# A change to a kernel

A Trainium2 kernel in raw Bass. Each change is traced through the code before it is run; then its result is given, and at the end why.

## The inputs

From the reference program:

~~~python
kernel_name = 'mk_gnn_ffn_d2_gnn_r8_4e29ac'
~~~

The reference program's inputs, by name, type and shape:

~~~text
x: float32 [1250, 512]
src: int32 [41250]
dst: int32 [41250]
edge_weight: float32 [41250]
L0_gnn_W: float32 [512, 512]
L0_ffn_ln1_g: float32 [512]
L0_ffn_ln1_b: float32 [512]
L0_ffn_wq: float32 [512, 512]
L0_ffn_wk: float32 [512, 512]
L0_ffn_wv: float32 [512, 512]
L0_ffn_wo: float32 [512, 512]
L0_ffn_ln2_g: float32 [512]
L0_ffn_ln2_b: float32 [512]
L0_ffn_wr: float32 [512, 64]
L0_ffn_w1: float32 [64, 512, 256]
L0_ffn_b1: float32 [64, 256]
L0_ffn_w2: float32 [64, 256, 512]
L0_ffn_b2: float32 [64, 512]
L1_gnn_W_l: float32 [512, 512]
L1_gnn_b_l: float32 [512]
L1_gnn_W_r: float32 [512, 512]
L1_gnn_gamma: float32 [512]
L1_gnn_beta: float32 [512]
L1_ffn_Wr: float32 [512, 8]
L1_ffn_W1: float32 [8, 512, 256]
L1_ffn_b1: float32 [8, 256]
L1_ffn_W2: float32 [8, 256, 512]
L1_ffn_b2: float32 [8, 512]
~~~

## The kernel

This version passes the check below. Parts that the changes do not touch are left out, as marked.

~~~python
from contextlib import ExitStack
import concourse.bass as bass
from concourse import mybir
F32 = mybir.dt.float32
BF16 = mybir.dt.bfloat16
I16 = mybir.dt.int16
U16 = mybir.dt.uint16
I32 = mybir.dt.int32
U32 = mybir.dt.uint32
ALU = mybir.AluOpType
ACT = mybir.ActivationFunctionType
AX = mybir.AxisListType
N = 1250
D = 512
P = 125
NT = N // P
# ... lines 17 to 19 left out
CHUNKS = [(0, 417), (417, 417), (834, 416)]
EDGES = 41250
EC = 125
# ... lines 23 to 32 stand in the diff
TOP = 2
E0, F0 = 64, 256
CAP = 2 * (N * TOP // E0)
E1, F1 = 8, 256
BR = 128
NB = (N * TOP + E1 * (BR - 1)) // BR
BLOCKS = -(-N // BR)
# ... lines 40 to 42 left out
class Chain:
    def __init__(self, engine, semaphore, at):
        self.engine, self.semaphore, self.at = engine, semaphore, at
    def __call__(self, instruction):
        self.at[0] += 1
        instruction.then_inc(self.semaphore, 1)
        self.engine.wait_ge(self.semaphore, self.at[0])
class Carve:
    def __init__(self, region, start=0):
        self.region, self.at = region, start
# ... lines 53 to 81 left out
def row_moments(dve, link, T, rows, t, var_ready):
    link(dve.bn_stats(T.stats[:], rows[:, t, :]))
    link(dve.bn_aggr(T.moments[:, t, :], T.stats[:]))
    dve.tensor_scalar(T.spread[:, t:t + 1], T.moments[:, t, 1:2], EPS, None, ALU.add).then_inc(var_ready, 1)
def row_roots(act, T, var_ready, std_ready, base=0):
    for t in range(NT):
        act.wait_ge(var_ready, base + t + 1)
        act.activation(T.std[:, t:t + 1], T.spread[:, t:t + 1], ACT.Sqrt).then_inc(std_ready, 1)
def normalize(dve, link, T, out, rows, t, gain=None, shift=None):
# ... lines 91 to 94 left out
    link(dve.scalar_tensor_tensor(out=out[:, t, :], in0=rows[:, t, :], scalar=T.moments[:, t, 0:1], in1=gain,
                                  op0=ALU.subtract, op1=ALU.mult))
# ... lines 97 to 102 left out
def constants(nc, T, S, A):
    with nc.Block() as block:
        @block.gpsimd
        def _(pool):
            pool.memset(T.ident[:], 0.0).then_inc(S.const_pool, 1)
            pool.memset(T.before[:], 1.0).then_inc(S.const_pool, 1)
            pool.wait_ge(S.const_pool, 2)
            pool.affine_select(out=T.ident[:], in_=T.ident[:], compare_op=ALU.not_equal, fill=1.0, base=0,
                               pattern=[[-1, 128]], channel_multiplier=1)
            pool.affine_select(out=T.before[:], in_=T.before[:], compare_op=ALU.is_gt, fill=0.0, base=0,
# ... lines 113 to 121 stand in the diff
            pool.iota(T.token_id[:], [[P, NT]], base=0, channel_multiplier=1, **exact)
# ... lines 123 to 130 stand in the diff
        def _(sp):
            sp.dma_start(T.x[0:120], A.x.rearrange("(t p) d -> p t d", t=NT)[0:120]).then_inc(S.x_loaded, 16)
            sp.dma_start(T.x[120:P], A.x.rearrange("(t p) d -> p t d", t=NT)[120:P]).then_inc(S.x_loaded, 16)
            sp.dma_start(T.w_a, A.L0_gnn_W.rearrange("(k p) n -> p k n", k=KD)).then_inc(S.w0_loaded, 16)
            sp.dma_start(T.dst_i, A.dst.rearrange("(p j e) -> p j e", j=CJ, e=EC)).then_inc(S.edges_loaded, 16)
            sp.dma_start(T.src_i, A.src.rearrange("(p j e) -> p j e", j=CJ, e=EC)).then_inc(S.edges_loaded, 16)
            sp.dma_start(T.wgt, A.edge_weight.rearrange("(p j e) -> p j e", j=CJ, e=EC)).then_inc(S.edges_loaded, 16)
            sp.dma_start(T.w_b, A.L0_ffn_wq.rearrange("(k p) n -> p k n", k=KD)).then_inc(S.wq_loaded, 16)
            for i, v in enumerate((A.L0_ffn_ln1_g, A.L0_ffn_ln1_b, A.L0_ffn_ln2_g, A.L0_ffn_ln2_b)):
                sp.dma_start(T.affine[:, i, :], v.rearrange("(o d) -> o d", o=1).to_broadcast([P, D]))\
# ... lines 141 to 146 stand in the diff
            dve.wait_ge(S.x_loaded, 32)
            for t in range(NT):
                row_moments(dve, link, T, T.x, t, S.z_var)
            for t in range(NT):
                dve.wait_ge(S.z_std, t + 1)
                normalize(dve, link, T, T.rows_a, T.x, t).then_inc(S.z_rows, 1)
        @block.scalar
        def _(act):
            row_roots(act, T, S.z_var, S.z_std)
            copy_transposed(act, T, T.feats, S, 0)
            for t in range(NT):
                act.wait_ge(S.z_done, t + 1)
                act.activation(T.rows_a[:, t, :], T.ps[:P, t % 8, :], ACT.Copy).then_inc(S.z_copied, 1)
        @block.tensor
        def _(pe):
# ... lines 162 to 164 left out
            for t in range(NT):
                if t >= 8:
                    pe.wait_ge(S.z_copied, t - 7)
                for k in range(KD):
                    last = pe.matmul(T.ps[:P, t % 8, :], T.feats[:, k, t * P:(t + 1) * P], T.w_a[:, k, :],
# ... lines 170 to 204 stand in the diff
            link = Chain(dve, S.dve_chain, T.dve_at)
            dve.wait_ge(S.edges_loaded, 48)
            dve.tensor_copy(T.dst_f, T.dst_i)
            link(dve.tensor_copy(T.src_f, T.src_i))
            link(dve.tensor_scalar(T.hi_f, T.src_f, float(P), None, ALU.is_ge))
# ... lines 210 to 316 stand in the diff
    link(last)
    dve.tensor_tensor(T.gap[:], T.top[:, :, 1], T.top[:, :, 0], ALU.subtract).then_inc(gap_ready, 1)
    for t in range(NT):
        last = dve.max_index(T.top_i[:, t, :], T.top[:, t, :], T.logits[:, t, 0:experts])
    link(last)
    link(dve.tensor_copy(T.expert[:], T.top_i[:, :, 0:TOP]))
    which = T.expert_iota[:, 0:experts].unsqueeze(1).to_broadcast([P, NT, experts])
    for j in range(TOP):
        last = dve.tensor_tensor(T.onehot[:, j, :, 0:experts], which,
                                 T.expert[:, :, j].unsqueeze(2).to_broadcast([P, NT, experts]), ALU.is_equal)
    link(last)
    dve.tensor_tensor(T.onehot[:, TOP, :, 0:experts], T.onehot[:, 0, :, 0:experts], T.onehot[:, 1, :, 0:experts],
                      ALU.add).then_inc(chosen, 1)
# ... lines 330 to 338 left out
        last = pe.matmul(out, T.before[:], T.onehot[:, TOP, t, 0:experts], start=(t == 0), stop=True)
# ... lines 340 to 352 left out
        last = dve.tensor_tensor(T.gate_rows[:, :, 0:experts], T.gate_rows[:, :, 0:experts], T.picked[:, :, 0:experts], ALU.add)
# ... lines 354 to 362 left out
def first_convolution(nc, T, S, A):
    with nc.Block() as block:
        @block.sync
        def _(sp):
            sp.dma_start(T.w_a, A.L0_ffn_wk.rearrange("(k p) n -> p k n", k=KD)).then_inc(S.wk_loaded, 16)
        @block.tensor
        def _(pe):
            for t in range(NT):
                if t >= 8:
                    pe.wait_ge(S.agg_used, t - 7)
                for k in range(NT):
                    last = pe.matmul(T.ps[:P, t % 8, :], T.at[:, k, t * P:(t + 1) * P], T.rows_a[:, k, :],
                                     start=(k == 0), stop=(k == NT - 1))
                last.then_inc(S.agg_done, 1)
            pe.wait_ge(S.agg_used, NT)
            transpose_rows(pe, T, T.rows_c, S.attn_rows, S, 1)
        @block.vector
        def _(dve):
            link = Chain(dve, S.dve_chain, T.dve_at)
            def residual(t):
                dve.wait_ge(S.agg_done, t + 1)
                dve.scalar_tensor_tensor(out=T.x[:, t, :], in0=T.ps[:P, t % 8, :], scalar=0.0, in1=T.x[:, t, :],
                                         op0=ALU.max, op1=ALU.add).then_inc(S.agg_used, 1)
# ... lines 386 to 399 left out
        def _(act):
            for t in range(NT):
                for half in range(2):
                    act.wait_ge(S.xf_var, 2 * t + half + 1)
                    act.activation(T.std[:, t:t + 1], T.spread[:, t:t + 1], ACT.Sqrt).then_inc(S.xf_std, 1)
            copy_transposed(act, T, T.feats, S, 1)
def projections(nc, T, S, A):
    with nc.Block() as block:
        @block.sync
        def _(sp):
            sp.dma_start(T.w_v, A.L0_ffn_wv.rearrange("(k p) n -> p k n", k=KD)).then_inc(S.wv_loaded, 16)
# ... lines 411 to 433 left out
        def _(act):
            j = 0
            for out in (T.qt, T.kt):
                for m in range(KD):
                    for c0, n in CHUNKS:
                        act.wait_ge(S.proj_done, j + 1)
                        act.activation(out[:, m, c0:c0 + n], T.ps[:, j % 8, 0:n], ACT.Copy).then_inc(S.proj_copied, 1)
                        j += 1
            for t in range(NT):
                act.wait_ge(S.proj_done, j + 1)
                act.activation(T.v[:, t, :], T.ps[:P, j % 8, :], ACT.Copy).then_inc(S.proj_copied, 1)
                j += 1
def attention(nc, T, S, A):
    steps = [(h, t) for h in range(NH) for t in range(NT)]
    LAST = N - CHUNKS[0][1]
# ... lines 449 to 452 left out
    with nc.Block() as block:
        @block.sync
        def _(sp):
            sp.dma_start(T.w_b, A.L0_ffn_wo.rearrange("(k p) n -> p k n", k=KD)).then_inc(S.wo_loaded, 16)
            sp.dma_start(T.w_r, A.L0_ffn_wr.rearrange("(k p) e -> p k e", k=KD)).then_inc(S.wr_loaded, 16)
# ... lines 458 to 494 left out
        def _(act):
            for n in range(len(steps)):
# ... lines 497 to 503 left out
                act.activation(T.probs[:, n % 2, 2 * CW:N], T.ps[:P, s + 2, twice:CW],
                               ACT.Exp, bias=T.neg_max[:, n % 4:n % 4 + 1], scale=SCALE,
                               accum_out=T.sums[:, n % 4, 1:2]).then_inc(S.exp_done, 1)
        @block.vector
        def _(dve):
# ... lines 509 to 515 left out
            def output(n):
# ... lines 517 to 521 left out
                dve.tensor_scalar(T.o[:, t, h * DH:(h + 1) * DH], T.ps[:P, 6, 0:DH],
                                  T.total[:, n % 2:n % 2 + 1], None, ALU.mult).then_inc(S.out_copied, 1)
# ... lines 524 to 536 left out
def first_router(nc, T, S, A):
    with nc.Block() as block:
# ... lines 539 to 582 left out
        def _(dve):
# ... lines 584 to 599 left out
            keep, at, last = T.keep, T.address, T.scratch
# ... lines 601 to 613 left out
        def _(sp):
            sp.dma_start(A.table0.rearrange("(c e) o -> c (e o)", e=E0), T.zero_ids[:CAP, :]).then_inc(S.table0_clear, 16)
            sp.wait_ge(S.x2_rows, NT)
            sp.dma_start(A.rows0.rearrange("(t p) d -> p t d", t=NT), T.rows_a).then_inc(S.rows0_stored, 16)
            sp.wait_ge(S.table0_filled, 16 * NT * TOP)
            sp.dma_start(T.ids[:CAP, 0:E0], A.table0.rearrange("(c e) o -> c (e o)", e=E0)).then_inc(S.ids0_loaded, 16)
            sp.wait_ge(S.ids0_loaded, 16)
            sp.wait_ge(S.rows0_stored, 16)
        @block.gpsimd
        def _(pool):
            pool.wait_ge(S.table0_clear, 16)
            pool.wait_ge(S.addresses_ready, 1)
            fill_table(pool, T, A.table0, CAP * E0, S.table0_filled)
# ... lines 627 to 629 left out
def gather_rows(pool, T, rows, slots, parts, count, ids_ready, turned, loaded):
    def column(q, r):
        pool.tensor_copy(T.ex_ids[:parts, r % 4:r % 4 + 1], T.ids[:parts, bass.ds(q * 4 + r, 1)]).then_inc(ids_ready, 1)
    def gather(q, r, last=False):
# ... lines 634 to 649 left out
def first_experts(nc, T, S, A):
# ... lines 651 to 663 left out
    with nc.Block() as block:
# ... lines 665 to 681 left out
        def _(pool):
            gather_rows(pool, T, A.rows0, T.ex, CAP, E0, S.ex_ids_ready, S.ex_turned, S.ex_loaded)
        @block.tensor
        def _(pe):
# ... lines 686 to 709 left out
            def step(q, r):
                hidden(q, r)
                if not isinstance(q, int) or WS * q + r > 0:
                    output(q, r - 1)
                if not is_last(q, r):
                    turn(q, r + 1)
# ... lines 716 to 723 left out
        def _(act):
# ... lines 725 to 733 left out
            def step(q, r):
                wait_count(act, S.eh_done, q, WS, r + 1)
                wait_count(act, S.ey_done, q, WS, r - 1)
                for f in range(FK):
                    last = act.activation(T.eh[:, r % 2, f, :], T.ps[:, 2 + r % 2, f * CAP:(f + 1) * CAP],
                                          ACT.Gelu_apprx_tanh, bias=T.eb1[:, f, bass.ds(q * WS + r, 1)])
                last.then_inc(S.eh_ready, 1)
                if not isinstance(q, int) or WS * q + r > 0:
                    store(q, r - 1)
# ... lines 743 to 747 left out
        def _(dve):
# ... lines 749 to 757 left out
            def step(q, r):
                if not isinstance(q, int) or WS * q + r > 0:
                    output(q, r - 1)
                if not is_last(q, r):
                    turned(q, r + 1)
# ... lines 763 to 765 left out
def second_convolution(nc, T, S, A):
    with nc.Block() as block:
        @block.gpsimd
        def _(pool):
            for t in range(NT):
                for j, rows in enumerate((T.rows_a, T.rows_c)):
                    pool.indirect_dma_start(rows[:, t, :], None, A.y0.rearrange("e c d -> (e c) d"),
                                            bass.IndirectOffsetOnAxis(ap=T.row_i[:, t, j:j + 1], axis=0))\
                        .then_inc(S.y_gathered[t], 16)
        @block.sync
        def _(sp):
            sp.dma_start(T.b2_rows, A.L0_ffn_b2).then_inc(S.b2_loaded, 16)
            sp.dma_start(T.w_a, A.L1_gnn_W_l.rearrange("(m p) n -> p m n", m=KD)).then_inc(S.wl_loaded, 16)
            sp.dma_start(T.w_b, A.L1_gnn_W_r.rearrange("(m p) n -> p m n", m=KD)).then_inc(S.wl_loaded, 16)
# ... lines 780 to 834 left out
        def _(act):
# ... lines 836 to 852 left out
            for m in range(KD):
                act.activation(T.conv[:, m, :], T.conv[:, m, :], ACT.Identity, bias=T.bn_shift[:, m:m + 1],
                               scale=T.bn_scale[:, m:m + 1]).then_inc(S.conv_normed, 1)
        @block.vector
        def _(dve):
# ... lines 858 to 894 left out
            for t in range(NT):
                dve.wait_ge(S.conv_turned, t + 1)
                dve.tensor_tensor(T.x[:, t, :], T.ps[:P, t % 8, :], T.x[:, t, :], ALU.add).then_inc(S.conv_added, 1)
def second_router(nc, T, S, A):
    with nc.Block() as block:
# ... lines 900 to 947 left out
        def _(dve):
# ... lines 949 to 971 left out
            within, row, at = T.keep, T.scratch, T.address
# ... lines 973 to 984 left out
            dve.tensor_copy(T.address_i[:], at[:]).then_inc(S.addresses_ready, 1)
# ... lines 986 to 989 left out
        def _(pool):
            pool.wait_ge(S.table1_clear, 16)
            pool.wait_ge(S.addresses_ready, 2)
            fill_table(pool, T, A.table1, BR * NB, S.table1_filled)
def second_experts(nc, T, S, A):
# ... lines 995 to 1011 left out
    with nc.Block() as block:
        @block.gpsimd
        def _(pool):
            gather_rows(pool, T, A.rows1, T.rx, BR, NB, S.rx_ids_ready, S.rx_turned, S.rx_loaded)
        @block.tensor
        def _(pe):
# ... lines 1018 to 1047 left out
            def step(q, r):
                if not is_first(q, r):
                    turn_hidden(q, r - 1)
                hidden(q, r)
                if not is_first(q, r):
                    output(q, r - 1)
                if not is_last(q, r):
                    turn(q, r + 1)
# ... lines 1056 to 1061 left out
        def _(act):
# ... lines 1063 to 1075 left out
            def step(q, r):
                if not is_first(q, r):
                    turned(q, r - 1)
                hidden(q, r)
                if not is_first(q, r):
                    store(q, r - 1)
# ... lines 1082 to 1088 left out
        def _(dve):
# ... lines 1090 to 1093 left out
            def hidden(q, r):
# ... lines 1095 to 1097 left out
                dve.tensor_tensor(T.rh_sum[:, r % 2, :], T.ps[:, 2 + r % 2, 0:F1],
                                  T.b1_of[:, bass.ds(e, 1), :].rearrange("p o f -> p (o f)"), ALU.add).then_inc(S.rh_summed, 1)
# ... lines 1100 to 1103 left out
            def step(q, r):
                hidden(q, r)
                if not is_first(q, r):
                    output(q, r - 1)
                if not is_last(q, r):
                    turned(q, r + 1)
# ... lines 1110 to 1113 left out
def finish(nc, T, S, A):
    with nc.Block() as block:
        @block.gpsimd
        def _(pool):
            for t in range(NT):
                for j, rows in enumerate((T.rows_a, T.rows_d)):
                    pool.indirect_dma_start(rows[:, t, :], None, A.y1.rearrange("b c d -> (b c) d"),
                                            bass.IndirectOffsetOnAxis(ap=T.row_i[:, t, j:j + 1], axis=0))\
                        .then_inc(S.y_gathered[t], 16)
        @block.tensor
        def _(pe):
            pe.wait_ge(S.b21_loaded, 16)
            for t in range(NT):
                if t >= 8:
                    pe.wait_ge(S.out_ready, t - 7)
                pe.matmul(T.ps[:P, t % 8, :], T.gates_t1[:, t * P:(t + 1) * P], T.b2_rows1, start=True, stop=True)\
                  .then_inc(S.bias1_done, 1)
        @block.vector
        def _(dve):
            link = Chain(dve, S.dve_chain, T.dve_at)
            for t in range(NT):
                dve.wait_ge(S.y_gathered[t], 64)
                dve.wait_ge(S.bias1_done, t + 1)
                for j, rows in enumerate((T.rows_a, T.rows_d)):
                    link(dve.scalar_tensor_tensor(out=T.x[:, t, :], in0=rows[:, t, :], scalar=T.gate[:, t, j:j + 1],
                                                  in1=T.x[:, t, :], op0=ALU.mult, op1=ALU.add))
                dve.tensor_tensor(T.x[:, t, :], T.ps[:P, t % 8, :], T.x[:, t, :], ALU.add).then_inc(S.out_ready, 1)
        @block.sync
        def _(sp):
            for t in range(NT):
                sp.wait_ge(S.out_ready, t + 1)
                for p0, p1 in ((0, 120), (120, P)):
                    sp.dma_start(A.out[t * P + p0:t * P + p1], T.x[p0:p1, t, :]).then_inc(S.out_stored, 16)
            sp.wait_ge(S.out_stored, 32 * NT)
def semaphores_by_name(semaphores):
    S = Named()
    S.tiles_copied, S.tiles_turned = semaphores("tiles_copied tiles_turned")
    S.const_pool, S.x_loaded, S.w0_loaded = semaphores("const_pool x_loaded w0_loaded")
# ... lines 1152 to 1164 stand in the diff
    S.wo_loaded, S.wr_loaded, S.exp_done = semaphores("wo_loaded wr_loaded exp_done")
    S.scores_done, S.out_copied, S.probs_copied = semaphores("scores_done out_copied probs_copied")
    S.probs_turned, S.values_done, S.max_ready = semaphores("probs_turned values_done max_ready")
    S.wo_used, S.wo_done, S.x2_rows = semaphores("wo_used wo_done x2_rows")
    S.logits_done, S.chosen, S.counted = semaphores("logits_done chosen counted")
    S.gates_ready, S.gates_turned, S.x2_var = semaphores("gates_ready gates_turned x2_var")
    S.x2_std, S.logits_ready, S.gap_ready = semaphores("x2_std logits_ready gap_ready")
    S.gap_exp, S.gates_t_ready, S.addresses_ready = semaphores("gap_exp gates_t_ready addresses_ready")
    S.rows_ready, S.table0_clear, S.rows0_stored = semaphores("rows_ready table0_clear rows0_stored")
    S.table0_filled, S.ids0_loaded = semaphores("table0_filled ids0_loaded")
    S.columns_loaded, S.ey_done, S.ex_ids_ready = semaphores("columns_loaded ey_done ex_ids_ready")
    S.ex_turned, S.ex_turned_copied, S.eh_ready = semaphores("ex_turned ex_turned_copied eh_ready")
    S.eh_done, S.ey_copied, S.columns_turned = semaphores("eh_done ey_copied columns_turned")
    S.eb1_ready, S.b2_loaded, S.wl_loaded = semaphores("eb1_ready b2_loaded wl_loaded")
    S.wl_turned, S.wl_copied, S.moe_added = semaphores("wl_turned wl_copied moe_added")
    S.bias_done, S.conv_rows, S.ct_ready = semaphores("bias_done conv_rows ct_ready")
    S.degrees_done, S.means_ready, S.sums_done = semaphores("degrees_done means_ready sums_done")
    S.conv_relu, S.conv_done, S.conv_normed = semaphores("conv_relu conv_done conv_normed")
    S.conv_added, S.conv_turned, S.conv_var = semaphores("conv_added conv_turned conv_var")
    S.conv_std, S.bn_var, S.bn_root = semaphores("conv_std bn_var bn_root")
    [S.bn_ready] = semaphores("bn_ready")
    S.ew_loaded = semaphores(" ".join(f"ew_loaded{i}" for i in range(4)))
    S.ex_loaded = semaphores(" ".join(f"ex_loaded{i}" for i in range(2)))
    S.ey_stored = semaphores(" ".join(f"ey_stored{i}" for i in range(2)))
    S.y_gathered = semaphores(" ".join(f"y_gathered{i}" for i in range(NT)))
    S.table1_clear, S.wr1_loaded, S.b21_loaded = semaphores("table1_clear wr1_loaded b21_loaded")
    S.f_rows, S.rows1_stored, S.w12_loaded = semaphores("f_rows rows1_stored w12_loaded")
    S.b11_loaded, S.table1_filled, S.ids1_loaded = semaphores("b11_loaded table1_filled ids1_loaded")
    S.logits1_done, S.f_var, S.f_std = semaphores("logits1_done f_var f_std")
    S.logits1_ready, S.rx_ids_ready, S.rx_turned = semaphores("logits1_ready rx_ids_ready rx_turned")
    S.rx_copied, S.rh_summed, S.rh_done = semaphores("rx_copied rh_summed rh_done")
    S.rh_ready, S.rh_copied, S.rh_turned = semaphores("rh_ready rh_copied rh_turned")
    S.ry_copied, S.ry_done, S.out_ready = semaphores("ry_copied ry_done out_ready")
    S.bias1_done, S.out_stored = semaphores("bias1_done out_stored")
    S.rx_loaded = semaphores(" ".join(f"rx_loaded{i}" for i in range(2)))
    S.ry_stored = semaphores(" ".join(f"ry_stored{i}" for i in range(2)))
    return S
def program(nc, A):
    with ExitStack() as stack:
        def sbuf(name, shape, dtype=F32):
            return stack.enter_context(nc.sbuf_tensor("b_" + name, shape, dtype))[:]
        def semaphores(names):
            return [stack.enter_context(nc.semaphore(name)) for name in names.split()]
        S = semaphores_by_name(semaphores)
# ... lines 1209 to 1212 left out
        A.rows1 = nc.dram_tensor("rows1", [N, D], F32).ap()
        A.y1 = nc.dram_tensor("y1", [NB, BR, D], F32).ap()
        T = Named()
        T.dve_at = [0]
        T.ps = stack.enter_context(nc.psum_tensor("ps", [128, 8, 512], F32))
        T.x = sbuf("x", [P, NT, D])
        T.ident = sbuf("ident", [128, 128])
# ... lines 1220 to 1226 stand in the diff
        T.token_id = sbuf("token_id", [P, NT], I32)
        T.zero_ids = sbuf("zero_ids", [128, E0], I32)
        T.ids = sbuf("ids", [128, E0], I32)
        T.ex_ids = sbuf("ex_ids", [128, 4], I32)
        T.stats = sbuf("stats", [P, 6])
        T.moments = sbuf("moments", [P, NT, 2])
        T.spread, T.std, T.rstd, T.gap = (sbuf(n, [P, NT]) for n in ("spread", "std", "rstd", "gap"))
        T.row_max, T.neg_max = (sbuf(n, [P, 4]) for n in ("row_max", "neg_max"))
        T.sums = sbuf("sums", [P, 4, 2])
        T.total = sbuf("total", [P, 2])
        T.top = sbuf("top", [P, NT, 8])
        T.top_i = sbuf("top_i", [P, NT, 8], U32)
        T.expert, T.gate, T.position, T.keep, T.address, T.scratch = (
            sbuf(n, [P, NT, TOP]) for n in ("expert", "gate", "position", "keep", "address", "scratch"))
        T.address_i, T.row_i = (sbuf(n, [P, NT, TOP], I32) for n in ("address_i", "row_i"))
        T.feature_rows = sbuf("feature_rows", [3 * KD, 128])
        T.feature = sbuf("feature", [128, 3, KD])
        T.bn_parts = sbuf("bn_parts", [128, KD, 3, 6])
        T.bn_moments = sbuf("bn_moments", [128, KD, 2])
# ... lines 1246 to 1257 stand in the diff
        T.block_expert_f = sbuf("block_expert_f", [BR, NB])
        T.block_expert = sbuf("block_expert", [BR, NB], I32)
        w_a, w_b = (sbuf(n, [128, KD, D]) for n in ("w_a", "w_b"))
        affine = sbuf("affine", [P, 4 * D])
        r1, r2, r5, r6 = (sbuf(n, [128, NT * D]) for n in ("r1", "r2", "r5", "r6"))
        r34 = sbuf("r34", [128, NT * N + NT * N // 2])
        T.w_a, T.w_b = w_a, w_b
        T.rows_a, T.rows_b, T.rows_c, T.rows_d = (rows_of(r) for r in (r1, r5, r6, r2))
        T.feats = feats_of(r2)
        T.at = r34[:P, 0:NT * N].rearrange("p (k n) -> p k n", k=NT)
        T.ct = r34[:P, NT * N:].bitcast(U16).rearrange("p (k n) -> p k n", k=NT)
        cut = Carve(r5)
# ... lines 1270 to 1285 stand in the diff
        adjacency(nc, T, S, A)
        first_convolution(nc, T, S, A)
        cut = Carve(r34[:, 0:NT * N])
        T.qt, T.kt = (cut(128, KD * N).rearrange("p (k n) -> p k n", k=KD) for _ in range(2))
        T.probs = cut(P, 2 * N).rearrange("p (s n) -> p s n", s=2)
        T.w_v = r6[:, 0:KD * D].rearrange("p (k d) -> p k d", k=KD)
        T.probs_t = r6[:P, 0:2 * N].rearrange("p (s n) -> p s n", s=2)
        T.v, T.o, T.ot = rows_of(r1), rows_of(r2), feats_of(r6)
# ... lines 1294 to 1300 left out
        T.gates_t, T.b2_rows = affine[:E0, 0:N], affine[:E0, N:N + D]
        first_router(nc, T, S, A)
        cut = Carve(r34[:, 0:NT * N])
        T.ew1 = cut(128, 4 * KD * F0).rearrange("p (s k f) -> p s k f", s=4, k=KD)
        T.ew2 = cut(128, 4 * F0 // 128 * D).rearrange("p (s k n) -> p s k n", s=4, k=F0 // 128)
        T.ex = cut(128, 2 * D).rearrange("p (s d) -> p s d", s=2)
        T.ex_t = cut(128, 2 * KD * CAP).rearrange("p (s k c) -> p s k c", s=2, k=KD)
        T.eh = cut(128, 2 * F0 // 128 * CAP).rearrange("p (s f c) -> p s f c", s=2, f=F0 // 128)
        T.ey = cut(128, 2 * D).rearrange("p (s d) -> p s d", s=2)
        T.eb1_rows = cut(E0, F0)
        T.eb1 = cut(128, F0 // 128 * E0).rearrange("p (f e) -> p f e", f=F0 // 128)
        first_experts(nc, T, S, A)
        T.ct_f = r34[:P, 0:NT * N].rearrange("p (k n) -> p k n", k=NT)
# ... lines 1314 to 1317 left out
        cut = Carve(r34)
# ... lines 1319 to 1323 left out
        cut = Carve(r6, E1 * F1)
# ... lines 1325 to 1329 left out
        cut = Carve(r1)
# ... lines 1331 to 1362 left out
~~~

## The check

Each version is built for the chip and then run in the instruction-level simulator with its race detector on. The run must end, and the outputs must be finite and agree with the reference within bounds. A version can fail by a data race, a semaphore race, a deadlock, NaN or inf, wrong values, a read of memory that it has not written, or a refusal by the build. The simulator fills memory that was never written with NaN and refuses most reads of bytes that still belong to an earlier tile.

## Change 1, to the kernel above

~~~diff
--- before.py
+++ after.py
@@ -23,10 +23,10 @@
 CJ = 3
 NCH = EDGES // EC
 NG = NCH // CJ
-WD = 25
-NW = N // WD
-NWP = 128
+WD = 16
+WINDOWS = -(-N // WD)
 WC = NT * WD
+UNROLL = 22
 NH = 8
 DH = D // NH
 SCALE = DH ** -0.5
@@ -113,9 +113,8 @@
                                pattern=[[1, P]], channel_multiplier=-1)
             exact = dict(allow_small_or_imprecise_dtypes=True)
             pool.iota(T.lo_iota[:], [[1, P]], base=0, channel_multiplier=0, **exact)
-            pool.iota(T.cell_iota[:, 0, :], [[N, NT], [1, WD]], base=0, channel_multiplier=0, **exact)
-            pool.iota(T.win_first[:], [[WD, NWP]], base=0, channel_multiplier=0, **exact)
-            pool.iota(T.group_id[:], [[1, 1]], base=0, channel_multiplier=1, **exact)
+            pool.iota(T.cell_iota[:], [[1, WC]], base=0, channel_multiplier=0, **exact)
+            pool.iota(T.win_starts[:], [[WD, WINDOWS]], base=0, channel_multiplier=0, **exact)
             pool.iota(T.expert_iota[:], [[1, E0]], base=0, channel_multiplier=0, **exact)
             pool.iota(T.block_iota[:], [[1, NB]], base=0, channel_multiplier=0, **exact)
             pool.iota(T.row_starts[:], [[BR, BLOCKS]], base=0, channel_multiplier=0, **exact)
@@ -123,8 +122,6 @@
             pool.iota(T.zero_ids[:], [[0, E0]], base=0, channel_multiplier=0, **exact)
         @block.vector
         def _(dve):
-            dve.memset(T.zeros_bf[:], 0.0)
-            dve.memset(T.win_range[:], 0.0)
             dve.memset(T.ones_bf[:], 1.0)
             dve.memset(T.ones[:], 1.0)
         @block.sync
@@ -141,6 +138,10 @@
                   .then_inc(S.affine_loaded, 16)
 def first_projection(nc, T, S, A):
     with nc.Block() as block:
+        @block.gpsimd
+        def _(pool):
+            pool.memset(T.at, 0.0)
+            pool.memset(T.ct, 0.0)
         @block.vector
         def _(dve):
             link = Chain(dve, S.dve_chain, T.dve_at)
@@ -170,35 +171,25 @@
                                      start=(k == 0), stop=(k == KD - 1))
                 last.then_inc(S.z_done, 1)
 def adjacency(nc, T, S, A):
-    def windows(engine, name, start, group, finish):
-        code = engine.alloc_register(name + "_code")
-        pairs = engine.alloc_register(name + "_pairs")
-        rest = engine.alloc_register(name + "_rest")
-        at = engine.alloc_register(name + "_group")
-        uses = [engine.alloc_register(f"{name}_uses{b}") for b in range(3)]
-        for b in range(3):
-            engine.reg_mov(uses[b], 1)
-        def visit(b):
-            group(b, engine.snap(at, min_val=0, max_val=NG - 1), uses[b])
-            engine.reg_add(at, at, 1)
-            engine.reg_add(uses[b], uses[b], 1)
-        with engine.Fori(0, NW // 2) as half:
-            for par in range(2):
-                w = half * 2 + par
-                engine.reg_load(code, T.ranges[0:1, bass.ds(w, 1)])
-                engine.reg_alu(at, code, 8, ALU.logical_shift_right)
-                engine.reg_alu(pairs, code, 1, ALU.logical_shift_right)
-                engine.reg_alu(pairs, pairs, 127, ALU.bitwise_and)
-                engine.reg_alu(rest, code, 1, ALU.bitwise_and)
-                start(w, par)
-                with engine.Fori(0, engine.snap(pairs, min_val=0, max_val=NG // 2)):
-                    visit(0)
-                    visit(1)
-                with engine.Fori(0, engine.snap(rest, min_val=0, max_val=1)):
-                    visit(2)
-                finish(w, par)
+    LAST = N - WD
+    def visits(engine, name, body, before=None):
+        count = engine.alloc_register(name + "_passes")
+        seen = engine.alloc_register(name + "_visits")
+        engine.reg_load(count, T.passes[0:1, 0:1])
+        engine.reg_mov(seen, 0)
+        with engine.Fori(0, engine.snap(count, min_val=1, max_val=WINDOWS)) as r:
+            if before:
+                before(r)
+            with engine.Fori(0, NG // UNROLL) as q:
+                body(q, engine.snap(seen, min_val=0, max_val=NG * WINDOWS))
+                engine.reg_add(seen, seen, UNROLL)
     def column(columns, g, width):
         return columns[:, bass.ds(g, 1), :].rearrange("e o j -> e (o j)").unsqueeze(2).to_broadcast([EC, CJ, width])
+    def window(engine, sums, g):
+        base = engine.value_load(T.base_row[0:1, bass.ds(g, 1)], min_val=0, max_val=LAST)
+        return sums[:, :, bass.ds(base, WD)]
+    def products(bank):
+        return T.ps[:P, bank, 0:WC].rearrange("p (k d) -> p k d", k=NT)
     with nc.Block() as block:
         @block.vector
         def _(dve):
@@ -210,107 +201,121 @@
             for k in range(2, NT):
                 link(dve.scalar_tensor_tensor(out=T.hi_f, in0=T.src_f, scalar=float(k * P), in1=T.hi_f,
                                               op0=ALU.is_ge, op1=ALU.add))
-            dve.scalar_tensor_tensor(out=T.lo_row, in0=T.hi_f, scalar=-float(P), in1=T.src_f,
-                                     op0=ALU.mult, op1=ALU.add)
-            dve.scalar_tensor_tensor(out=T.cell_row, in0=T.hi_f, scalar=float(N), in1=T.dst_f,
-                                     op0=ALU.mult, op1=ALU.add)
+            dve.scalar_tensor_tensor(out=T.lo_row, in0=T.hi_f, scalar=-float(P), in1=T.src_f, op0=ALU.mult, op1=ALU.add)
             dve.tensor_reduce(T.group_min, T.dst_f, AX.XY, ALU.min)
             link(dve.tensor_reduce(T.group_max, T.dst_f, AX.XY, ALU.max))
-            link(dve.tensor_scalar(T.group_min, T.group_min, float(WD - 1), None, ALU.subtract))
-            dve.tensor_scalar(T.hit, T.win_first[:], T.group_min, None, ALU.is_ge)
-            link(dve.tensor_scalar(T.hit2, T.win_first[:], T.group_max, None, ALU.is_le))
-            link(dve.tensor_tensor(T.hit, T.hit, T.hit2, ALU.mult))
-            dve.tensor_scalar(T.group_min, T.group_id[:], float(NG), None, ALU.subtract)
-            link(dve.tensor_scalar(T.group_max, T.group_id[:], 1.0, None, ALU.add))
-            dve.tensor_scalar(T.hit2, T.hit, T.group_min, None, ALU.mult)
-            link(dve.tensor_scalar(T.hit, T.hit, T.group_max, None, ALU.mult))
+            link(dve.tensor_scalar(T.group_min, T.group_min, float(LAST), None, ALU.min))
+            dve.tensor_scalar(T.base_rows, T.ones[:NG, :], T.group_min, None, ALU.mult)
+            link(dve.tensor_tensor(T.group_max, T.group_max, T.group_min, ALU.subtract))
+            link(dve.tensor_scalar(T.further, T.win_starts[:], T.group_max, None, ALU.is_le))
+            link(dve.tensor_reduce(T.group_max, T.further, AX.X, ALU.add))
             dve.sem_inc(S.prep_done, 1)
             dve.wait_ge(S.prep_transposed, 1)
-            dve.tensor_reduce(T.win_range[:, 0:1], T.ps[:, 3, 0:NG], AX.X, ALU.min)
-            link(dve.tensor_reduce(T.win_range[:, 1:2], T.ps[:, 4, 0:NG], AX.X, ALU.max))
-            link(dve.tensor_scalar(T.win_range[:, 0:1], T.win_range[:, 0:1], -1.0, float(NG), ALU.min, ALU.add))
-            link(dve.tensor_scalar(T.win_end[:], T.win_range[:, 0:1], 1.0, None, ALU.add))
-            link(dve.tensor_tensor(T.win_end[:], T.win_range[:, 1:2], T.win_end[:], ALU.max))
-            link(dve.tensor_tensor(T.win_end[:], T.win_end[:], T.win_range[:, 0:1], ALU.subtract))
-            dve.scalar_tensor_tensor(out=T.win_range[:, 0:1], in0=T.win_range[:, 0:1], scalar=256.0, in1=T.win_end[:],
-                                     op0=ALU.mult, op1=ALU.add).then_inc(S.range_ready, 1)
-            for a, columns in enumerate((T.lo_col, T.cell_col, T.w_col)):
-                last = dve.tensor_copy(columns, T.ps[:P, a, 0:NCH].rearrange("q (j p) -> q p j", p=NG))
-            last.then_inc(S.columns_ready, 1)
-            dve.wait_ge(S.range_transposed, 1)
-            dve.tensor_copy(T.ranges[:], T.ps[0:1, 7, 0:NWP]).then_inc(S.ranges_ready, 1)
-            dve.wait_ge(S.ranges_ready, 1)
-            dve.wait_ge(S.columns_ready, 1)
-            parity = [0]
-            def start(w, par):
-                parity[0] = par
-            def group(b, g, uses):
-                dve.wait_ge(S.buffer_free[b], uses)
-                dve.tensor_tensor(T.sources[:, b], T.lo_iota[:].unsqueeze(1).to_broadcast([EC, CJ, P]),
-                                  column(T.lo_col, g, P), ALU.is_equal).then_inc(S.sources_ready[b], 1)
-                dve.tensor_tensor(T.cells[:, b], T.cell_iota[:, parity[0], :].unsqueeze(1).to_broadcast([EC, CJ, WC]),
-                                  column(T.cell_col, g, WC), ALU.is_equal).then_inc(S.cells_ready[b], 1)
-            def finish(w, par):
-                dve.tensor_scalar(T.cell_iota[:, 1 - par, :], T.cell_iota[:, par, :], float(WD), None, ALU.add)\
-                   .then_inc(S.window_moved, 1)
-                dve.wait_ge(S.window_moved, w + 1)
-            windows(dve, "dve", start, group, finish)
+            for a, columns in enumerate((T.lo_col, T.hi_col, T.dst_col, T.w_col)):
+                dve.tensor_copy(columns, T.ps[:P, a, 0:NCH].rearrange("q (j p) -> q p j", p=NG))
+            dve.tensor_copy(T.base_all, T.ps[:P, 4, 0:NG])
+            link(dve.tensor_reduce(T.further[0:1, 0:1], T.ps[0:1, 5, 0:NG], AX.X, ALU.max))
+            link(dve.tensor_copy(T.passes[:], T.further[0:1, 0:1]))
+            link(dve.tensor_scalar(T.hi_col, T.hi_col, float(WD), 1.0, ALU.mult, ALU.add))
+            dve.sem_inc(S.columns_ready, 1)
+            def next_pass(r):
+                every = T.base_all.unsqueeze(2).to_broadcast([EC, NG, CJ])
+                dve.wait_ge(S.at_added, r * NG + 2)
+                dve.wait_ge(S.ct_added, r * NG + 2)
+                steps = [
+                    lambda: dve.tensor_tensor(T.rel_col, T.dst_col, every, ALU.subtract),
+                    lambda: dve.tensor_scalar(T.base_now, T.base_all, float(LAST), None, ALU.min),
+                    lambda: dve.tensor_scalar(T.valid_col, T.rel_col, 0.0, None, ALU.is_ge),
+                    lambda: dve.scalar_tensor_tensor(out=T.valid_col, in0=T.rel_col, scalar=float(WD), in1=T.valid_col,
+                                                     op0=ALU.is_lt, op1=ALU.mult),
+                    lambda: dve.tensor_tensor(T.cell_col, T.dst_col, T.base_now.unsqueeze(2).to_broadcast([EC, NG, CJ]),
+                                              ALU.subtract),
+                    lambda: dve.tensor_tensor(T.cell_col, T.cell_col, T.hi_col, ALU.add),
+                    lambda: dve.tensor_tensor(T.cell_col, T.cell_col, T.valid_col, ALU.mult),
+                    lambda: dve.tensor_scalar(T.cell_col, T.cell_col, 1.0, None, ALU.subtract),
+                    lambda: dve.tensor_scalar(T.base_all, T.base_all, float(WD), None, ALU.add),
+                    lambda: dve.tensor_copy(T.base_row[:], T.base_now[0:1, :]),
+                ]
+                for i, step in enumerate(steps):
+                    if i > 0:
+                        dve.wait_ge(S.pass_step, r * len(steps) + i)
+                    step().then_inc(S.pass_step, 1)
+            def add_counts(q, i, seen):
+                dve.wait_ge(S.products_done, seen + (i + 3))
+                sums = window(dve, T.ct, q * UNROLL + i)
+                dve.wait_ge(S.ct_added, seen + (i + 2))
+                dve.tensor_tensor(sums, sums, products(i % 2), ALU.add).then_inc(S.ct_added, 1)
+            def body(q, seen):
+                for i in range(UNROLL):
+                    g, b = q * UNROLL + i, i % 2
+                    dve.wait_ge(S.products_done, seen + (i + 1))
+                    dve.tensor_tensor(T.sources[:, b], T.lo_iota[:].unsqueeze(1).to_broadcast([EC, CJ, P]),
+                                      column(T.lo_col, g, P), ALU.is_equal).then_inc(S.sources_ready, 1)
+                    dve.tensor_tensor(T.cells[:, b], T.cell_iota[:].unsqueeze(1).to_broadcast([EC, CJ, WC]),
+                                      column(T.cell_col, g, WC), ALU.is_equal).then_inc(S.cells_ready, 1)
+                    if i >= 2:
+                        add_counts(q, i - 2, seen)
+                for i in range(UNROLL - 2, UNROLL):
+                    add_counts(q, i, seen)
+            dve.sem_inc(S.ct_added, 2)
+            visits(dve, "dve", body, next_pass)
+        @block.gpsimd
+        def _(pool):
+            def body(q, seen):
+                for i in range(UNROLL):
+                    pool.wait_ge(S.weights_copied, seen + (i + 3))
+                    sums = window(pool, T.at, q * UNROLL + i)
+                    pool.wait_ge(S.at_added, seen + (i + 2))
+                    pool.tensor_tensor(sums, sums, T.copied[:, i % 2, :].rearrange("p (k d) -> p k d", k=NT), ALU.add)\
+                        .then_inc(S.at_added, 1)
+            pool.sem_inc(S.at_added, 2)
+            pool.wait_ge(S.columns_ready, 1)
+            visits(pool, "pool", body)
         @block.scalar
         def _(act):
-            def group(b, g, uses):
-                act.wait_ge(S.sources_ready[b], uses)
-                for j in range(CJ):
-                    last = act.activation(T.weighted[:, b, j, :], T.sources[:, b, j, :], ACT.Copy,
-                                          scale=T.w_col[:, bass.ds(g, 1), j])
-                last.then_inc(S.weighted_ready[b], 1)
-            def finish(w, par):
-                act.wait_ge(S.window_done, w + 1)
-                act.activation(T.ct[:, :, bass.ds(w * WD, WD)],
-                               T.ps[:P, par, 0:WC].rearrange("p (k d) -> p k d", k=NT), ACT.Copy)
-                act.activation(T.at[:, :, bass.ds(w * WD, WD)],
-                               T.ps[:P, par, WC:2 * WC].rearrange("p (k d) -> p k d", k=NT), ACT.Copy)\
-                    .then_inc(S.bank_free, 1)
+            def copy_weights(i, seen):
+                act.wait_ge(S.products_done, seen + (i + 3))
+                act.wait_ge(S.at_added, seen + (i + 1))
+                act.activation(T.copied[:, i % 2, :], T.ps[:P, 2 + i % 2, 0:WC], ACT.Copy).then_inc(S.weights_copied, 1)
+            def body(q, seen):
+                for i in range(UNROLL):
+                    act.wait_ge(S.sources_ready, seen + (i + 1))
+                    for j in range(CJ):
+                        last = act.activation(T.weighted[:, i % 2, j, :], T.sources[:, i % 2, j, :], ACT.Copy,
+                                              scale=T.w_col[:, bass.ds(q * UNROLL + i, 1), j])
+                    last.then_inc(S.weighted_ready, 1)
+                    if i > 0:
+                        copy_weights(i - 1, seen)
+                copy_weights(UNROLL - 1, seen)
+            act.sem_inc(S.weights_copied, 2)
             act.wait_ge(S.columns_ready, 1)
-            act.wait_ge(S.ranges_ready, 1)
             act.preload_act_table(ACT.Copy)
-            act.sem_inc(S.bank_free, 2)
-            windows(act, "act", lambda w, par: None, group, finish)
+            visits(act, "act", body)
         @block.tensor
         def _(pe):
-            parity = [0]
-            def start(w, par):
-                parity[0] = par
-                pe.wait_ge(S.bank_free, w + 1)
-                pe.matmul(T.ps[:P, par, 0:2 * WC], T.zeros_bf[:, 0:P], T.zeros_bf[:, 0:2 * WC],
-                          start=True, stop=False, skip_group_check=True)
-            def group(b, g, uses):
-                par = parity[0]
-                pe.wait_ge(S.sources_ready[b], uses)
-                pe.wait_ge(S.cells_ready[b], uses)
-                for j in range(CJ):
-                    pe.matmul(T.ps[:P, par, 0:WC], T.sources_bf[:, b, j, :, 1], T.cells_bf[:, b, j, :, 1],
-                              start=False, stop=False, skip_group_check=True)
-                pe.wait_ge(S.weighted_ready[b], uses)
-                for j in range(CJ):
-                    last = pe.matmul(T.ps[:P, par, WC:2 * WC], T.weighted[:, b, j, :], T.cells[:, b, j, :],
-                                     start=False, stop=False, skip_group_check=True)
-                last.then_inc(S.buffer_free[b], 1)
-            def finish(w, par):
-                pe.matmul(T.ps[:P, par, 0:2], T.zeros_bf[:, 0:P], T.zeros_bf[:, 0:2],
-                          start=False, stop=True, skip_group_check=True).then_inc(S.window_done, 1)
+            def body(q, seen):
+                for i in range(UNROLL):
+                    b = i % 2
+                    pe.wait_ge(S.ct_added, seen + (i + 1))
+                    pe.wait_ge(S.weights_copied, seen + (i + 1))
+                    pe.wait_ge(S.cells_ready, seen + (i + 1))
+                    for j in range(CJ):
+                        pe.matmul(T.ps[:P, b, 0:WC], T.sources_bf[:, b, j, :, 1], T.cells_bf[:, b, j, :, 1],
+                                  start=(j == 0), stop=(j == CJ - 1))
+                    pe.wait_ge(S.weighted_ready, seen + (i + 1))
+                    for j in range(CJ):
+                        last = pe.matmul(T.ps[:P, 2 + b, 0:WC], T.weighted[:, b, j, :], T.cells[:, b, j, :],
+                                         start=(j == 0), stop=(j == CJ - 1))
+                    last.then_inc(S.products_done, 1)
             pe.wait_ge(S.prep_done, 1)
-            for a, rows in enumerate((T.lo_row, T.cell_row, T.wgt)):
+            for a, rows in enumerate((T.lo_row, T.hi_f, T.dst_f, T.wgt)):
                 for j in range(CJ):
                     pe.transpose(T.ps[:P, a, j * NG:(j + 1) * NG], rows[:, j, :], T.ident[:NG, :NG])
-            pe.transpose(T.ps[:, 3, 0:NG], T.hit2, T.ident[:NG, :NG])
-            pe.transpose(T.ps[:, 4, 0:NG], T.hit, T.ident[:NG, :NG]).then_inc(S.prep_transposed, 1)
-            pe.wait_ge(S.range_ready, 1)
-            pe.transpose(T.ps[:, 7, 0:NWP], T.win_range[:], T.ident[:]).then_inc(S.range_transposed, 1)
+            pe.transpose(T.ps[:, 4, 0:NG], T.base_rows, T.ident[:NG, :NG])
+            pe.transpose(T.ps[0:1, 5, 0:NG], T.group_max, T.ident[:NG, :NG]).then_inc(S.prep_transposed, 1)
             pe.wait_ge(S.columns_ready, 1)
-            pe.wait_ge(S.ranges_ready, 1)
-            for b in range(3):
-                pe.sem_inc(S.buffer_free[b], 1)
-            windows(pe, "pe", start, group, finish)
+            pe.sem_inc(S.products_done, 2)
+            visits(pe, "pe", body)
 def choose(dve, link, T, experts, chosen, gap_ready):
     for t in range(NT):
         last = dve.max(T.top[:, t, :], T.logits[:, t, 0:experts])
@@ -1152,13 +1157,10 @@
     S.edges_loaded, S.wq_loaded, S.affine_loaded = semaphores("edges_loaded wq_loaded affine_loaded")
     S.dve_chain, S.z_var, S.z_std = semaphores("dve_chain z_var z_std")
     S.z_rows, S.z_done, S.z_copied = semaphores("z_rows z_done z_copied")
-    S.prep_done, S.prep_transposed, S.range_ready = semaphores("prep_done prep_transposed range_ready")
-    S.columns_ready, S.range_transposed, S.ranges_ready = semaphores("columns_ready range_transposed ranges_ready")
-    S.window_moved, S.window_done, S.bank_free = semaphores("window_moved window_done bank_free")
-    S.buffer_free = semaphores(" ".join(f"buffer_free{i}" for i in range(3)))
-    S.sources_ready = semaphores(" ".join(f"sources_ready{i}" for i in range(3)))
-    S.cells_ready = semaphores(" ".join(f"cells_ready{i}" for i in range(3)))
-    S.weighted_ready = semaphores(" ".join(f"weighted_ready{i}" for i in range(3)))
+    S.prep_done, S.prep_transposed, S.columns_ready = semaphores("prep_done prep_transposed columns_ready")
+    S.at_added, S.ct_added, S.pass_step = semaphores("at_added ct_added pass_step")
+    S.products_done, S.sources_ready, S.cells_ready = semaphores("products_done sources_ready cells_ready")
+    S.weights_copied, S.weighted_ready = semaphores("weights_copied weighted_ready")
     S.wk_loaded, S.agg_used, S.agg_done = semaphores("wk_loaded agg_used agg_done")
     S.attn_rows, S.xf_var, S.xf_std = semaphores("attn_rows xf_var xf_std")
     S.wv_loaded, S.proj_copied, S.proj_done = semaphores("wv_loaded proj_copied proj_done")
@@ -1220,7 +1222,6 @@
         T.before = sbuf("before", [P, P], BF16)
         T.ones_bf = sbuf("ones_bf", [P, 128], BF16)
         T.ones = sbuf("ones", [128, 128])
-        T.zeros_bf = sbuf("zeros_bf", [P, 512], BF16)
         T.expert_iota = sbuf("expert_iota", [P, E0])
         T.block_iota = sbuf("block_iota", [BR, NB])
         T.row_starts = sbuf("row_starts", [BR, BLOCKS])
@@ -1246,12 +1247,10 @@
         T.bn_std, T.bn_scale, T.bn_shift = (sbuf(n, [128, KD]) for n in ("bn_std", "bn_scale", "bn_shift"))
         T.w_r = sbuf("w_r", [128, KD, E0])
         T.lo_iota = sbuf("lo_iota", [P, P], I16)
-        T.cell_iota = sbuf("cell_iota", [P, 2, WC], I16)
-        T.win_first = sbuf("win_first", [NG, NWP], I16)
-        T.group_id = sbuf("group_id", [NG, 1])
-        T.win_range = sbuf("win_range", [128, 128])
-        T.win_end = sbuf("win_end", [128, 1])
-        T.ranges = sbuf("ranges", [1, NWP], I32)
+        T.cell_iota = sbuf("cell_iota", [P, WC], I16)
+        T.win_starts = sbuf("win_starts", [NG, WINDOWS], I16)
+        T.base_row = sbuf("base_row", [1, NG], I32)
+        T.passes = sbuf("passes", [1, 1], I32)
         T.w_r1 = sbuf("w_r1", [128, KD, E1])
         T.totals = sbuf("totals", [BR, E1])
         T.first_block = sbuf("first_block", [BR, E1 + 1])
@@ -1270,16 +1269,21 @@
         T.dst_i, T.src_i = (cut(NG, CJ * EC, I32).rearrange("p (j e) -> p j e", j=CJ) for _ in range(2))
         T.wgt, T.dst_f, T.src_f, T.hi_f, T.lo_row, T.cell_row = (
             cut(NG, CJ * EC).rearrange("p (j e) -> p j e", j=CJ) for _ in range(6))
-        T.hit, T.hit2 = cut(NG, NWP), cut(NG, NWP)
+        T.base_rows = cut(NG, 128)
+        T.further = cut(NG, WINDOWS)
         T.group_min, T.group_max = cut(NG, 1), cut(NG, 1)
-        T.lo_col, T.cell_col, T.w_col = (cut(EC, NG * CJ).rearrange("e (g j) -> e g j", j=CJ) for _ in range(3))
+        T.base_all, T.base_now = cut(EC, NG), cut(EC, NG)
+        cut = Carve(r2)
+        T.lo_col, T.hi_col, T.dst_col, T.w_col, T.rel_col, T.valid_col, T.cell_col = (
+            cut(EC, NG * CJ).rearrange("e (g j) -> e g j", j=CJ) for _ in range(7))
         cut = Carve(r6)
-        T.sources = cut(EC, 3 * CJ * P).rearrange("e (b j s) -> e b j s", b=3, j=CJ)
-        T.weighted = cut(EC, 3 * CJ * P).rearrange("e (b j s) -> e b j s", b=3, j=CJ)
-        T.cells = cut(EC, 3 * CJ * WC).rearrange("e (b j c) -> e b j c", b=3, j=CJ)
-        T.sources_bf = r6[:EC, 0:3 * CJ * P].bitcast(BF16).rearrange("e (b j s h) -> e b j s h", b=3, j=CJ, h=2)
-        T.cells_bf = r6[:EC, 6 * CJ * P:6 * CJ * P + 3 * CJ * WC].bitcast(BF16)\
-            .rearrange("e (b j c h) -> e b j c h", b=3, j=CJ, h=2)
+        T.sources = cut(EC, 2 * CJ * P).rearrange("e (b j s) -> e b j s", b=2, j=CJ)
+        T.weighted = cut(EC, 2 * CJ * P).rearrange("e (b j s) -> e b j s", b=2, j=CJ)
+        T.cells = cut(EC, 2 * CJ * WC).rearrange("e (b j c) -> e b j c", b=2, j=CJ)
+        T.copied = cut(P, 2 * WC).rearrange("p (b c) -> p b c", b=2)
+        T.sources_bf = r6[:EC, 0:2 * CJ * P].bitcast(BF16).rearrange("e (b j s h) -> e b j s h", b=2, j=CJ, h=2)
+        T.cells_bf = r6[:EC, 4 * CJ * P:4 * CJ * P + 2 * CJ * WC].bitcast(BF16)\
+            .rearrange("e (b j c h) -> e b j c h", b=2, j=CJ, h=2)
         T.affine = affine[:].rearrange("p (a d) -> p a d", a=4)
         constants(nc, T, S, A)
         first_projection(nc, T, S, A)
~~~

### Trace

1. Hunks in order.
 - Constants: WD 25→16, WINDOWS = ceil(1250/16) = 79, WC = 160, UNROLL = 22. NW and NWP go.
 - `constants`: `cell_iota` becomes 0..159 and `win_starts` is 0,16,..; `win_first`, `group_id` and the memsets of `zeros_bf` and `win_range` go.
 - `first_projection`: Pool memsets `T.at` and `T.ct`.
 - `adjacency`: windows outside and groups inside become passes outside and all 110 groups inside. Products go to banks 0/1 (counts) and 2/3 (weights), then are added into `ct` by DVE and into `at` by Pool.
 - Semaphores: the window set is replaced by `at_added`, `ct_added`, `pass_step`, `products_done`, `sources_ready`, `cells_ready`, `weights_copied`, `weighted_ready`.
 - Tiles: `base_row`, `passes`, `win_starts` are new; columns move to r2; r6 is recut for two buffers plus `copied`.

2. Constants: NCH = 41250/125 = 330, NG = 110, 110/22 = 5 trips exactly, LAST = 1234. UNROLL is even, so `i % 2` continues the parity of the global group number n across trips and passes.

3. Space. r5 uses 8·375 + 128 + 79 + 2 + 220 = 3429 of 5120 columns. r2 uses 7·330 = 2310. r6 uses 750 + 750 + 960 + 320 = 2780. `cells_bf` starts at 4·3·125 = 1500, where `cells` starts, and spans 960; `sources_bf` spans 0:750. Both views match their f32 tiles. Named tiles shrink overall.

4. Do the memsets clash with anything? `T.at` is r34[:P, 0:12500] and `T.ct` the U16 view of the remaining 6250 f32 columns, exactly 12500 U16. The printed lines of `first_projection` use x, r1, r2, w_a and PSUM, not r34. The memsets carry no increment. The first reads are in the next block; the same crossing carries `ones`, memset in `constants` without an increment and read in adjacency. Both end at the block's close, in a block of their own, so each accumulator is zero before its first add.

5. Is r2 free in adjacency? `feats` lives there and is consumed by the matmuls of `first_projection`, which end with that block. It is refilled in `first_convolution` by `copy_transposed(act, T, T.feats, S, 1)`, after adjacency. `rows_a` (r1) is not touched.

6. Preparation. `group_min` is clipped to 1234; `base_rows` broadcasts it over 128 columns, and its transpose puts base[g] on every partition of bank 4. `further` marks starts 0,16,.. not above max−base, so its sum is floor(range/16)+1 passes. Example: range 15 gives 1, range 16 gives 2. Its transpose [110,1]→[1,110] goes to bank 5 partition 0 and its maximum to `passes`. In-place writes to `group_min`, `group_max` and `further` each follow a `link`. `dve.sem_inc(S.prep_done, 1)` follows the last link, so the transposes of `lo_row`, `hi_f`, `dst_f`, `wgt` see finished data. The four arrays use 330 of 512 columns in banks 0 to 3.

7. Columns: five copies run without links, then `link(dve.tensor_reduce(...))` waits for an instruction behind them; the Trainium skill calls the DVE queue strict FIFO and says a held-off read-after-write needs a semaphore, which this later completion supplies. `hi_col` = 16·hi+1 is linked before `dve.sem_inc(S.columns_ready, 1)`. Act, Pool and PE all wait on that before `reg_load` of `passes`; DVE has linked its write.

8. Cell arithmetic. rel = dst − base_all, valid is 0 ≤ rel < 16, and cell = valid·(dst − base_now + 16·hi + 1) − 1. An invalid edge gives −1, matching no iota value. When base_all exceeds 1234, base_now = 1234 and dst ≤ 1249 gives an offset ≤ 15, inside the hi slot. The maximum cell is 9·16+15 = 159. Each edge is valid in exactly one pass, since base_all advances by 16. Window end is 1234+16 = 1250, in bounds.

9. Ordering of `next_pass`: each of 10 steps i>0 waits r·10+i, so step 8 waits for step 7's `cell_col`, and step 9 for step 8's `base_all`. Question: step 9's `base_row` is not waited for directly; is it read early? DVE's first `value_load` sits after `dve.wait_ge(S.products_done, seen + (i + 3))`; that count needs PE's group n, which needs `cells_ready` n+1, incremented by a DVE instruction queued behind step 9. Pool's load sits after `weights_copied` n+3, further down the same chain. Closed by those two waits.

10. Overwriting `base_row` in the next pass: `dve.wait_ge(S.at_added, r * NG + 2)` means every Pool add of the earlier passes completed, and each add follows its load. For r=0 the value 2 comes from Pool's `sem_inc`, issued before any wait, so no cycle.

11. Count run, n = 0: DVE waits products_done ≥ 1 against PE's initial 2, writes `sources[0]`, `cells[0]`. PE waits ct_added 1, weights_copied 1 (both initially 2), cells_ready 1, then weighted_ready 1; finishing gives products_done 3. n = 2: DVE needs products_done 3, meaning group 0 is done; PE needs ct_added 3, the add of group 0, which DVE issues right after producing group 2. PE also needs weights_copied 3, issued by Act at i=1 after group 0. n = 21: the closing loop adds 20 and 21. At n = 22 DVE needs products_done 23, group 20. No engine waits on its own later work. Last, n = 109: ct_added reaches 112, equal to 1·110+2 for pass 1.

12. Buffers. `weighted[b]` for n is rewritten by Act after `copy_weights(n-2)`, which waited for products_done n+1, so PE has finished reading it; at i = 0 the trailing `copy_weights(UNROLL - 1, seen)` covers even n−1. `copied[b]` for n waits at_added n+1, the add of n−2. `sources[b]` is read by Act for n−2 before `weighted_ready`, which precedes that product. All closed.

13. PSUM. DVE reads bank n%2 and Act reads 2 + n%2 after products_done n+3; PE returns to either only after ct_added and weights_copied n+1. PE meanwhile writes the other parity. In the group loop DVE and Act never share a bank. Each bank holds one accumulation group at a time with `start=(j == 0)`, which the Trainium skill requires of the first matmul to clear the written bits; 160 columns fit.

14. Read-modify-write order: overlapping windows of neighbouring groups are guarded by `ct_added` n+2 and `at_added` n+2, each the completion of the preceding add on the same engine. The Pool add takes SBUF operands only; the DVE add has a single PSUM input and writes U16 to SBUF. A base odd in U16 elements is element-aligned, which is the skill's rule. Counts are small integers, exact in fp32.

15. Semaphores: each new one is incremented by one engine only, and where it has an initial `sem_inc`, that precedes the engine's loop. Passes may differ with data, but all engines load the same `passes`.

16. Builder risk: 22 `value_load` calls per loop body on DVE and Pool, with `snap` values, use registers. The printed lines show no limit, and the Trainium skill does not say. This stays as residual doubt. Removed names (`zeros_bf`, `win_range`, `ranges`, `NW`) appear in no printed surviving line.

17. Weighing: no fault was found. The riskiest access is the `base_row` load after an unwaited step 9, closed by `products_done` n+3 through `cells_ready`. Register use is the chief remaining doubt. The forecast is a pass.

Verdict before the run: it passes the check (chance of passing: 83 in 100).

### Result

The version passed the check.

## Why change 1 passed

A near version was refused by the build:

~~~text
ValueError: I-951 (InstTensorTensor): ins[1], tensor 'ps', is in PSUM, which the Pool engine (nc.gpsimd) cannot read or write, and the compiler refuses it. Issue this instruction on nc.vector or nc.scalar, or give it a tensor in SBUF
  line 261, in adjacency: @block.gpsimd
  line 271, in _: visits(pool, "pool", body, lambda r: pool.wait_ge(S.base_ready, r + 1))
  line 184, in visits: body(q, engine.snap(seen, min_val=0, max_val=NG * WINDOWS))
  line 268, in body: pool.tensor_tensor(sums, sums, products(i % 2, 1), ALU.add).then_inc(S.at_added, 1)
~~~

From that version to this one (the hunks that bear on the fault; 3 others are left out):

~~~diff
--- before.py
+++ after.py
@@ -189,6 +189,6 @@
         base = engine.value_load(T.base_row[0:1, bass.ds(g, 1)], min_val=0, max_val=LAST)
         return sums[:, :, bass.ds(base, WD)]
-    def products(bank, part):
-        return T.ps[:P, bank, part * WC:(part + 1) * WC].rearrange("p (k d) -> p k d", k=NT)
+    def products(bank):
+        return T.ps[:P, bank, 0:WC].rearrange("p (k d) -> p k d", k=NT)
     with nc.Block() as block:
         @block.vector
@@ -263,13 +264,18 @@
             def body(q, seen):
                 for i in range(UNROLL):
+                    pool.wait_ge(S.weights_copied, seen + (i + 3))
                     sums = window(pool, T.at, q * UNROLL + i)
-                    pool.wait_ge(S.products_done, seen + (i + 3))
                     pool.wait_ge(S.at_added, seen + (i + 2))
-                    pool.tensor_tensor(sums, sums, products(i % 2, 1), ALU.add).then_inc(S.at_added, 1)
+                    pool.tensor_tensor(sums, sums, T.copied[:, i % 2, :].rearrange("p (k d) -> p k d", k=NT), ALU.add)\
+                        .then_inc(S.at_added, 1)
             pool.sem_inc(S.at_added, 2)
             pool.wait_ge(S.columns_ready, 1)
-            visits(pool, "pool", body, lambda r: pool.wait_ge(S.base_ready, r + 1))
+            visits(pool, "pool", body)
         @block.scalar
         def _(act):
+            def copy_weights(i, seen):
+                act.wait_ge(S.products_done, seen + (i + 3))
+                act.wait_ge(S.at_added, seen + (i + 1))
+                act.activation(T.copied[:, i % 2, :], T.ps[:P, 2 + i % 2, 0:WC], ACT.Copy).then_inc(S.weights_copied, 1)
             def body(q, seen):
                 for i in range(UNROLL):
@@ -279,4 +285,8 @@
                                               scale=T.w_col[:, bass.ds(q * UNROLL + i, 1), j])
                     last.then_inc(S.weighted_ready, 1)
+                    if i > 0:
+                        copy_weights(i - 1, seen)
+                copy_weights(UNROLL - 1, seen)
+            act.sem_inc(S.weights_copied, 2)
             act.wait_ge(S.columns_ready, 1)
             act.preload_act_table(ACT.Copy)
@@ -288,5 +298,5 @@
                     b = i % 2
                     pe.wait_ge(S.ct_added, seen + (i + 1))
-                    pe.wait_ge(S.at_added, seen + (i + 1))
+                    pe.wait_ge(S.weights_copied, seen + (i + 1))
                     pe.wait_ge(S.cells_ready, seen + (i + 1))
                     for j in range(CJ):
@@ -295,5 +305,5 @@
                     pe.wait_ge(S.weighted_ready, seen + (i + 1))
                     for j in range(CJ):
-                        last = pe.matmul(T.ps[:P, b, WC:2 * WC], T.weighted[:, b, j, :], T.cells[:, b, j, :],
+                        last = pe.matmul(T.ps[:P, 2 + b, 0:WC], T.weighted[:, b, j, :], T.cells[:, b, j, :],
                                          start=(j == 0), stop=(j == CJ - 1))
                     last.then_inc(S.products_done, 1)
@@ -1150,6 +1160,6 @@
     S.prep_done, S.prep_transposed, S.columns_ready = semaphores("prep_done prep_transposed columns_ready")
     S.at_added, S.ct_added, S.pass_step = semaphores("at_added ct_added pass_step")
-    S.base_ready, S.products_done, S.sources_ready = semaphores("base_ready products_done sources_ready")
-    S.cells_ready, S.weighted_ready = semaphores("cells_ready weighted_ready")
+    S.products_done, S.sources_ready, S.cells_ready = semaphores("products_done sources_ready cells_ready")
+    S.weights_copied, S.weighted_ready = semaphores("weights_copied weighted_ready")
     S.wk_loaded, S.agg_used, S.agg_done = semaphores("wk_loaded agg_used agg_done")
     S.attn_rows, S.xf_var, S.xf_std = semaphores("attn_rows xf_var xf_std")
@@ -1271,4 +1281,5 @@
         T.weighted = cut(EC, 2 * CJ * P).rearrange("e (b j s) -> e b j s", b=2, j=CJ)
         T.cells = cut(EC, 2 * CJ * WC).rearrange("e (b j c) -> e b j c", b=2, j=CJ)
+        T.copied = cut(P, 2 * WC).rearrange("p (b c) -> p b c", b=2)
         T.sources_bf = r6[:EC, 0:2 * CJ * P].bitcast(BF16).rearrange("e (b j s h) -> e b j s h", b=2, j=CJ, h=2)
         T.cells_bf = r6[:EC, 4 * CJ * P:4 * CJ * P + 2 * CJ * WC].bitcast(BF16)\
~~~

The change gives Pool the add into `T.at`, and the weighted products come out of matmuls in PSUM. That is where it could most easily have broken. The near version issued `pool.tensor_tensor(sums, sums, products(i % 2, 1), ALU.add)`, and the build refused it: `ins[1], tensor 'ps', is in PSUM`, which Pool cannot read or write. The message and the Trainium skill's PSUM page state the same rule.

This version gives Pool `T.copied[:, i % 2, :]`, cut from r6 in SBUF. ScalarE, which may read PSUM, fills it: `act.activation(T.copied[:, i % 2, :], T.ps[:P, 2 + i % 2, 0:WC], ACT.Copy)`.

Besides Act's wait for `products_done` at `seen + (i + 3)` before it reads the bank, the extra hop needs three orders. Pool waits `weights_copied` at `seen + (i + 3)` before reading. Act waits `at_added` at `seen + (i + 1)`, so the add of two groups earlier has finished with the slot. PE waits `weights_copied` at `seen + (i + 1)` before reusing bank 2 + b. The weighted products moved to banks 2 and 3, so in the group loop the DVE reads of banks 0 and 1 and the Act reads never share a bank.

Pool's base load is also ordered without the dropped `base_ready`, because `weights_copied` follows `products_done`, which follows `cells_ready`, queued behind the `base_row` copy.

The trace in hindsight. The forecast was right. Step 14 decided it, with "The Pool add takes SBUF operands only"; steps 12 and 13 closed the copy's slots and banks, and step 9 the base load. One clause is false: step 4 puts the memsets "in a block of their own", but they share the block of `first_projection` with its vector, scalar and tensor sections; the conclusion needs only that this block closes before adjacency. The recounts hold: r5 3429, r2 2310, r6 2780, top cell 159, `ct_added` 112 after 110 groups. The result settles step 16's doubt for the build: 22 `value_load` calls per body on DVE and Pool were accepted. Step 4 rested the memsets on the block's close, with part of that block left out; step 16 guessed nothing but left the register limit open. How the chip orders the unwaited `base_row` copy is not run.

To carry over. When a change moves an elementwise add of matmul results to Pool, check that every operand is in SBUF; where ScalarE stages the PSUM data, check the wait before each read, the wait before the slot is rewritten, and the wait before the bank is reused.
